# A change to a kernel

A Trainium2 kernel in raw Bass. Each change is traced through the code before it is run; then its result is given, and at the end why.

## The inputs

From the reference program:

~~~python
kernel_name = 'mk_flamingo_gated_d1_seqx_r2_9a48d0'
~~~

The reference program's inputs, by name, type and shape:

~~~text
x: float32 [16, 224, 512]
ctx_1024: float32 [16, 750, 512]
g_xattn: float32 [1]
g_ffn: float32 [1]
L0_ffn_gate_w: float32 [512, 8]
L0_ffn_w1: float32 [8, 512, 256]
L0_ffn_w2: float32 [8, 256, 512]
L0_ffn_w3: float32 [8, 512, 256]
~~~

## The kernel

This version passes the check below. Parts that the changes do not touch are left out, as marked.

~~~python
import concourse.bass as bass
from concourse import mybir
from contextlib import ExitStack
import numpy as np
F32 = mybir.dt.float32
F16 = mybir.dt.float16
I32 = mybir.dt.int32
U32 = mybir.dt.uint32
ALU = mybir.AluOpType
ACT = mybir.ActivationFunctionType
AX = mybir.AxisListType
B, S, D = 16, 224, 512
C = 750
E, HID, TOPK = 8, 256, 2
T = B * S
EPS = 1e-5
X_BITS = 10
TOP = 15
BIAS, MANT = 127, 23
HID_BITS = TOP - 2 * ((D - 1).bit_length() + TOP)
PARTS = ((0, 0), (0, 1), (1, 0))
A_BITS = -(D - 1).bit_length()
E_MIN = BIAS - 127 + TOP
P = 128
TT = S // 2
CR, NC = 125, 6
NQ = NC // 2
CS = CR + 1
KD = D // P
KH = HID // P
EB = T // P
TRASH = E * EB
NB = (T * TOPK) // P + E - 1
PEEL = 3
AHEAD = 2
NBM = NB + AHEAD
RING = 6
assert (NB - AHEAD - 1) % RING == 0
def hold(eng, sem, value):
    eng.wait_ge(sem, value)
    eng.nop(nofuse=True)
def later(i, n):
    return not isinstance(i, int) or i >= n
class Seq:
    def __init__(self, eng, sem, base=0):
        self.eng, self.sem, self.base, self.n = eng, sem, base, 0
    def done(self, ins):
        self.n += 1
        return ins.then_inc(self.sem, 1)
    def hold(self):
        hold(self.eng, self.sem, self.base + self.n)
    def settle(self):
        self.eng.wait_ge(self.sem, self.base + self.n)
def build(nc, x, ctx, g_xattn, g_ffn, gate_w, w1, w2, w3, out):
    xf_dram = nc.dram_tensor("xf_rows", (T + P, D), F32).ap()
    table = nc.dram_tensor("route_table", ((TRASH + 1) * P, 2), I32).ap()
    st = ExitStack()
    with st:
        def sb(name, shape, dt=F32):
            return st.enter_context(nc.sbuf_tensor(name, shape, dt))
        def ps(name, shape, dt=F32):
            return st.enter_context(nc.psum_tensor(name, shape, dt))
        def sem(name):
            return st.enter_context(nc.semaphore(name))
        w13 = sb("w13", [P, E * KD * 2 * 2 * HID], F16)
        w2s = sb("w2s", [P, E * KH * 2 * D], F16)
        w_raw = sb("w_raw", [P, KD * HID])
        w_max = sb("w_max", [P, 1])
        w_gmax = sb("w_gmax", [P, 1])
        w_exp = sb("w_exp", [P, 1], I32)
        w_expf = sb("w_expf", [P, 1])
        w_s = sb("w_s", [P, 1], I32)
        w_inv = sb("w_inv", [P, 3, E], I32)
        w1_s = sb("w1_s", [P, E])
        q_tmp = sb("q_tmp", [P, 2, E])
        Q = sb("Q", [P, E * 3])
# ... lines 77 to 84 left out
        tok = sb("tok", [TT, 2])
# ... lines 86 to 89 left out
        ctx_raw = sb("ctx_raw", [P, NC, D])
        ctx_part = [[sb(f"ctx_part{u}{h}", [CR, NC, D], F16) for h in range(2)] for u in range(2)]
        ctxT_buf = [sb(f"ctxT{u}", [P, 2 * KD * NC * CS], F16) for u in range(2)]
        ctxT = [b[:, :].rearrange("p (g c) -> p g c", g=2 * KD) for b in ctxT_buf]
        ctx_max = sb("ctx_max", [P, 1])
        ctx_gmax = sb("ctx_gmax", [P, 1])
        ctx_exp = sb("ctx_exp", [P, 1], I32)
        ctx_expf = sb("ctx_expf", [P, 1])
        ctx_s = [sb(f"ctx_s{u}", [P, 1], I32) for u in range(2)]
        ctx_inv = sb("ctx_inv", [P, 1], I32)
# ... lines 100 to 111 left out
        mv1 = sb("mv1", [TT, 2, 2])
# ... lines 113 to 120 left out
        M = sb("M", [TT, 2, E])
        R = sb("R", [TT, 2, E])
        dl = sb("dl", [TT, 2, E])
        ex = sb("ex", [TT, 2, E])
        sm = sb("sm", [TT, 2])
        rs = sb("rs", [TT, 2])
        pos_e = sb("pos_e", [TT, 2, E])
        pos_o = sb("pos_o", [TT, 2, TOPK, E])
        pos_f = sb("pos_f", [TT, 2 * TOPK])
        pos_i = [sb(f"pos_i{u}", [TT, 2 * TOPK], I32) for u in range(2)]
        route = [sb(f"route{u}", [TT, 2, TOPK, 2], I32) for u in range(2)]
# ... lines 132 to 151 left out
        bank = [ps(f"bank{n}", [P, 512]) for n in range(8)]
# ... lines 153 to 158 left out
        pool_seq = sem("pool_seq")
        dve_seq = sem("dve_seq")
        tanh_ready = sem("tanh_ready")
        table_ready = sem("table_ready")
        x_loaded = [sem(f"x_loaded{u}") for u in range(2)]
        ctx_loaded = [sem(f"ctx_loaded{q}") for q in range(NQ)]
        ctx_max_ready, ctx_gmax_ready, ctx_scaled = (sem(n) for n in ("ctx_max_ready", "ctx_gmax_ready", "ctx_scaled"))
        ctx_high, ctx_split = sem("ctx_high"), sem("ctx_split")
        a_high, a_split, xn_high = sem("a_high"), sem("a_split"), sem("xn_high")
        w_loaded, w_max_ready, w_gmax_ready, w_scaled = (sem(n) for n in ("w_loaded", "w_max_ready", "w_gmax_ready", "w_scaled"))
        w_high, w_split, q_ready, cols_ready = (sem(n) for n in ("w_high", "w_split", "q_ready", "cols_ready"))
        ctxT_made, ctxT_ready = sem("ctxT_made"), sem("ctxT_ready")
        h_made, a_ready, attn_part = sem("h_made"), sem("a_ready"), sem("attn_part")
# ... lines 172 to 174 left out
        mv1_ready, mv2_ready, rstd1_ready, rstd2_ready = (sem(n) for n in ("mv1_ready", "mv2_ready", "rstd1_ready", "rstd2_ready"))
        logits_made, mask_ready, rank_made, pos_read = (sem(n) for n in ("logits_made", "mask_ready", "rank_made", "pos_read"))
        dl_ready, ex_ready = sem("dl_ready"), sem("ex_ready")
        route_ready = sem("route_ready")
# ... lines 179 to 190 left out
        added = sem("added")
        def batches(eng, body, seq=None, steps=0):
            for i in range(PEEL):
                body(i, i % 2, i // 2)
            pairs = (B - 1 - PEEL) // 2
            with eng.Fori(0, pairs) as it:
                if seq:
                    total, seq.base, seq.n = seq.base + seq.n, it * steps + (seq.base + seq.n), 0
                body(it * 2 + PEEL, PEEL % 2, it + PEEL // 2)
                body(it * 2 + (PEEL + 1), (PEEL + 1) % 2, it + (PEEL + 1) // 2)
                if seq:
                    assert seq.n == steps, seq.n
            if seq:
                seq.base, seq.n = total + pairs * steps, 0
            body(B - 1, (B - 1) % 2, (B - 1) // 2)
        def weight_at(kind, e, part):
            if kind == 2:
                return w2s[:, bass.ds(e * (KH * 2 * D), KH * 2 * D)].rearrange("p (k h n) -> p k h n", k=KH, h=2)[:, :, part, :]
            return w13[:, bass.ds(e * (KD * 4 * HID), KD * 4 * HID)].rearrange("p (k h n) -> p k h n", k=KD, h=2)[:, :, part, kind * HID:(kind + 1) * HID]
        def first_matrix(body, i, u, h):
            if not later(i, 1):
                body(0, 2, E - 1)
            elif u:
                body(h * 3 + 1, 0, h)
            else:
                body(h * 3, 2, h - 1)
        def second_matrix(body, i, u, h):
            if u:
                body(h * 3 + 2, 1, h)
# ... lines 220 to 228 left out
            def load_x(i, u):
                sp.dma_start(x_sb[u][:, :, :], x[bass.ds(i * S, S), :].rearrange("(t p) d -> p t d", p=TT)).then_inc(x_loaded[u], 16)
            def load_ctx(i, q):
                sp.dma_start(ctx_raw[0:CR, 2 * q:2 * q + 2, :],
                             ctx[bass.ds(i * C + 2 * q * CR, 2 * CR), :].rearrange("(c p) d -> p c d", p=CR)).then_inc(ctx_loaded[q], 16)
# ... lines 234 to 253 left out
            def store_rows(j):
                sp.wait_ge(x2_ready, j * 2 + 2)
                sp.dma_start(out[bass.ds(j * S, S), :].rearrange("(t p) d -> p t d", p=TT), x2[:, :, :]).then_inc(x2_stored, 16)
            def store_norm(j):
                sp.wait_ge(xf_ready, j * 2 + 2)
                sp.dma_start(xf_dram[bass.ds(j * S, S), :].rearrange("(t p) d -> p t d", p=TT), xf[:, :, :]).then_inc(xf_stored, 16)
            def step(i, u, h, load_two=True):
                last = isinstance(i, int) and i == B - 1
                if later(i, 1):
                    store_rows(i - 1)
                    if not last:
                        load_x(i + 1, 1 - u)
                    store_norm(i - 1)
                if load_two:
                    for q in range(NQ - 1):
                        sp.wait_ge(ctx_split, i * NQ + (NQ + q + 1))
                        load_ctx(i + 2, q)
                second_matrix(load_weight, i, u, h)
                if load_two:
                    sp.wait_ge(ctx_split, i * NQ + 2 * NQ)
                    load_ctx(i + 2, NQ - 1)
                if not last:
                    first_matrix(load_weight, i + 1, 1 - u, h + u)
# ... lines 277 to 305 left out
        def _(pool):
# ... lines 307 to 319 left out
            seq.done(g.iota(init_i, pattern=[[1, TRASH + 1]], base=0, channel_multiplier=TRASH + 1))
            seq.done(g.memset(init_t[:, :, :], 0))
            seq.hold()
            seq.done(g.memset(ctx_max[:, :], 0.0))
            seq.done(g.affine_select(out=ident[:, :], in_=ident[:, :], compare_op=ALU.not_equal, fill=1.0, base=0, pattern=[[-1, P]], channel_multiplier=1))
            seq.done(g.affine_select(out=lower[:, :], in_=lower[:, :], compare_op=ALU.is_gt, fill=0.0, base=0, pattern=[[1, TT]], channel_multiplier=-1))
            seq.hold()
            seq.done(g.tensor_copy(ident16[:, :], ident[:, :]))
            def inv_std(mv, at, ready, out_ready, n):
                hold(pool, ready, n)
                seq.done(g.tensor_scalar(ve[:, at:at + 2], mv[:, :, 1], EPS, None, ALU.add))
                seq.hold()
                g.tensor_tensor(rstd[:, at:at + 2], ve[:, at:at + 2], neg_half[:, at:at + 2], ALU.pow).then_inc(out_ready, 1)
            def max_over_partitions(dst, src, ready, out_ready, n):
                hold(pool, ready, n)
                g.partition_all_reduce(dst, src, P, bass.bass_isa.ReduceOp.max).then_inc(out_ready, 1)
            def weight_max(n, kind, e):
                max_over_partitions(w_gmax[:, :], w_max[:, :], w_max_ready, w_gmax_ready, n + 1)
            def exps(j):
                hold(pool, dl_ready, j + 1)
                g.tensor_tensor(ex[:, :, :].rearrange("p t e -> p (t e)"), euler[:, :], dl[:, :, :].rearrange("p t e -> p (t e)"), ALU.pow).then_inc(ex_ready, 1)
            def send_routes(j, v):
                hold(pool, route_ready, j + 1)
                for t in range(2):
                    for k in range(TOPK):
                        m = t * TOPK + k
                        g.indirect_dma_start(out=table, out_offset=bass.IndirectOffsetOnAxis(ap=pos_i[v][:, m:m + 1], axis=0),
                                             in_=route[v][:, t, k, :], in_offset=None).then_inc(routed[v], 16)
            max_over_partitions(ctx_gmax[:, :], ctx_max[:, :], ctx_max_ready, ctx_gmax_ready, 1)
            inv_std(mv1, 0, mv1_ready, rstd1_ready, 1)
            pool.wait_ge(table_ready, 48)
            def step(i, u, h):
                last = isinstance(i, int) and i == B - 1
                if later(i, 1):
                    inv_std(mv2, 2, mv2_ready, rstd2_ready, i)
                if later(i, 2):
                    send_routes(i - 2, u)
                first_matrix(weight_max, i, u, h)
                if not last:
                    max_over_partitions(ctx_gmax[:, :], ctx_max[:, :], ctx_max_ready, ctx_gmax_ready, i + 2)
                    inv_std(mv1, 0, mv1_ready, rstd1_ready, i + 2)
                second_matrix(weight_max, i, u, h)
                if later(i, 1):
                    exps(i - 1)
            batches(pool, step, seq, 4)
            inv_std(mv2, 2, mv2_ready, rstd2_ready, B)
            send_routes(B - 2, (B - 2) % 2)
            exps(B - 1)
            send_routes(B - 1, (B - 1) % 2)
            pool.wait_ge(phase2, 1)
            for v in range(2):
                pool.wait_ge(routed[v], 16 * 2 * TOPK * B // 2)
            def gather(b, n, lap):
                hold(pool, meta_loaded[n], lap * 16 + 16)
                g.indirect_dma_start(out=xg[n % 2], out_offset=None, in_=xf_dram,
                                     in_offset=bass.IndirectOffsetOnAxis(ap=meta[n][:, 0:1], axis=0)).then_inc(gathered[n % 2], 16)
            def scatter(b, n):
                pool.wait_ge(y_ready, b + 1)
                if not (isinstance(b, int) and b == 0):
                    hold(pool, added, b * 16)
                g.indirect_dma_start(out=out, out_offset=bass.IndirectOffsetOnAxis(ap=meta[n][:, 0:1], axis=0),
                                     in_=y_sb[n % 2], in_offset=None, compute_op=ALU.add).then_inc(added, 16)
            for b in range(AHEAD):
                gather(b, b, 0)
# ... lines 384 to 394 left out
        def _(act):
            a = nc.scalar
            act.wait_ge(small_loaded, 48)
            a.activation(g_tanh[:, :], g_raw[:, :], ACT.Tanh).then_inc(tanh_ready, 1)
            def ctx_high_part(i, u, q):
                if q == 0:
                    hold(act, ctx_scaled, i + 1)
                    if later(i, 2):
                        act.wait_ge(attn_part, i * NQ - NQ)
                c = slice(2 * q, 2 * q + 2)
                a.activation(ctx_part[u][0][:, c, :], ctx_raw[0:CR, c, :], ACT.Copy, scale=ctx_s[u][0:CR, :].bitcast(F32)).then_inc(ctx_high, 1)
            def ctxT_out(i, u, c):
                act.wait_ge(ctxT_made, i * NC + c + 1)
                a.activation(ctxT[u][:, :, c * CS:c * CS + CR], T_half[c % 2], ACT.Copy).then_inc(ctxT_ready, 1)
            def gelu(i, u, q):
                n, m = i * NQ + q, (u + q) % 2
                act.wait_ge(h_made, n + 1)
                if later(i, 1) or q == 2:
                    act.wait_ge(a_split, n - 1)
                a.activation(a_f[m][:, :], H_ps[m][0:CR, 0:2 * S], ACT.Gelu_apprx_tanh, scale=h_s[u][0:CR, :]).then_inc(a_ready, 1)
                act.wait_ge(a_ready, n + 1)
                if later(i, 1):
                    act.wait_ge(attn_part, n + 1 - NQ)
                a.activation(a_part[0][:, 2 * q:2 * q + 2, :].rearrange("p c s -> p (c s)"), a_f[m][:, :], ACT.Copy, scale=a_s[u][0:CR, :]).then_inc(a_high, 1)
            def xfT_out(idx, t):
                act.wait_ge(small_made, idx + 1)
                a.activation(xfT[:, t, :, :], X_ps[:, 0:KD * TT].rearrange("p (k r) -> p k r", k=KD), ACT.Copy).then_inc(small_ready, 1)
            def xnT_high(idx, u, t):
                act.wait_ge(small_made, idx + 1)
                a.activation(xnT[u][:, 0, :, t * TT:(t + 1) * TT], X_ps[:, 0:KD * TT].rearrange("p (k r) -> p k r", k=KD), ACT.Copy, scale=2.0 ** X_BITS).then_inc(xn_high, 1)
            def weight_high(n, kind, e):
                hold(act, w_scaled, n + 1)
                a.activation(weight_at(kind, e, 0), w_raw[:, :].rearrange("p (k n) -> p k n", k=(KD, KD, KH)[kind]), ACT.Copy, scale=w_s[:, :].bitcast(F32)).then_inc(w_high, 1)
            for q in range(NQ):
                ctx_high_part(0, 0, q)
            for c in range(NC):
                ctxT_out(0, 0, c)
            for t in range(2):
                xnT_high(t, 0, t)
            act.wait_ge(table_ready, 48)
            def step(i, u, h):
                last = isinstance(i, int) and i == B - 1
                gelu(i, u, 0)
                gelu(i, u, 1)
                if later(i, 1):
                    xfT_out(i * 4, 0)
                gelu(i, u, 2)
                if later(i, 1):
                    xfT_out(i * 4 + 1, 1)
                if not last:
                    ctx_high_part(i + 1, 1 - u, 0)
                    ctx_high_part(i + 1, 1 - u, 1)
                first_matrix(weight_high, i, u, h)
                if not last:
                    for c in range(2):
                        ctxT_out(i + 1, 1 - u, c)
                    ctx_high_part(i + 1, 1 - u, 2)
                    for t in range(2):
                        xnT_high(i * 4 + 2 + t, 1 - u, t)
                    for c in range(2, NC):
                        ctxT_out(i + 1, 1 - u, c)
                second_matrix(weight_high, i, u, h)
            batches(act, step)
            for t in range(2):
                xfT_out((B - 1) * 4 + 2 + t, t)
            def rows_high(b, u):
                act.wait_ge(xgT_made, b + 1)
                a.activation(xgT[u][0], T_ps[u][:, :], ACT.Copy, scale=2.0 ** X_BITS).then_inc(xgT_high, 1)
            def hid_high(b):
                act.wait_ge(hhT_made, b + 1)
                a.activation(hhT[0], bank[6][:, 0:KH * P], ACT.Copy).then_inc(hhT_high, 1)
            rows_high(0, 0)
            def y_out(b, u):
                act.wait_ge(y_made, b + 1)
                if not (isinstance(b, int) and b < 2):
                    act.wait_ge(added, (b - 1) * 16)
                a.activation(y_sb[u], O_ps[u][:, :], ACT.Copy, scale=cols[u][:, 1:2]).then_inc(y_ready, 1)
            def step2(b, n, lap):
# ... lines 473 to 475 left out
                rows_high(b + 1, 1 - u)
                act.wait_ge(cols_ready, b + 1)
                act.wait_ge(up_made, b + 1)
                if not first_:
                    act.wait_ge(hh_ready, b)
# ... lines 481 to 487 left out
        def _(dve):
            v = nc.vector
            seq = Seq(dve, dve_seq)
            dve.wait_ge(pool_seq, POOL_START)
            seq.done(v.tensor_scalar(init_i, init_i, P - 1, None, ALU.bitwise_and))
            seq.settle()
            v.tensor_scalar(init_t[:, :, 0], init_i, float(T), None, ALU.add).then_inc(consts, 1)
            def norm_stats(src, mv, ready):
                for t in range(2):
                    seq.done(v.bn_stats(stats[:, t, :], src[:, t, :]))
                seq.hold()
                for t in range(2):
                    last = v.bn_aggr(mv[:, t, :], stats[:, t, :])
                    if t == 0:
                        seq.done(last)
                last.then_inc(ready, 1)
            def scale_from(gmax, exp, expf, inv, s):
                seq.done(v.tensor_scalar(exp, gmax.bitcast(I32), MANT, None, ALU.logical_shift_right))
                seq.settle()
                seq.done(v.tensor_scalar(expf, exp, float(E_MIN), float(1 << MANT), ALU.max, ALU.mult))
                seq.settle()
                seq.done(v.tensor_scalar(inv, expf, float((TOP - 1) << MANT), None, ALU.subtract))
                return v.tensor_scalar(s, expf, -1.0, float((2 * BIAS + TOP - 1) << MANT), ALU.mult, ALU.add)
            def context_max(i):
                for q in range(NQ):
                    dve.wait_ge(ctx_loaded[q], i * 16 + 16)
                v.tensor_reduce(ctx_max[0:CR, :], ctx_raw[0:CR, :, :], AX.XY, ALU.max, apply_absolute_value=True).then_inc(ctx_max_ready, 1)
            def context_scale(i, u):
                dve.wait_ge(ctx_gmax_ready, i + 1)
                seq.done(scale_from(ctx_gmax[:, :], ctx_exp[:, :], ctx_expf[:, :], ctx_inv[:, :], ctx_s[u][:, :]))
                seq.settle()
                inv = ctx_inv[:, :].bitcast(F32)
                seq.done(v.tensor_scalar(a_s[u][:, :], ctx_s[u][:, :].bitcast(F32), 2.0 ** A_BITS, None, ALU.mult))
                seq.done(v.tensor_scalar(o_s[u][:, :], inv, inv, g_tanh[:, 0:1], ALU.mult, ALU.mult))
                seq.settle()
                seq.done(v.tensor_scalar(o_s[u][:, :], o_s[u][:, :], 2.0 ** -A_BITS, None, ALU.mult))
                seq.settle()
                v.tensor_scalar(h_s[u][:, :], inv, 2.0 ** -X_BITS, None, ALU.mult).then_inc(ctx_scaled, 1)
            def context_low(i, u, q):
                dve.wait_ge(ctx_high, i * NQ + q + 1)
                c = slice(2 * q, 2 * q + 2)
                v.scalar_tensor_tensor(ctx_part[u][1][:, c, :], ctx_raw[0:CR, c, :], ctx_s[u][0:CR, :].bitcast(F32), ctx_part[u][0][:, c, :],
                                       ALU.mult, ALU.subtract).then_inc(ctx_split, 1)
            def a_low(i, u, q):
                m = (u + q) % 2
                dve.wait_ge(a_high, i * NQ + q + 1)
                c = slice(2 * q, 2 * q + 2)
                high, low = (a_part[h][:, c, :].rearrange("p c s -> p (c s)") for h in range(2))
                v.scalar_tensor_tensor(low, a_f[m][:, :], a_s[u][0:CR, :], high, ALU.mult, ALU.subtract).then_inc(a_split, 1)
            def stats1(i, u, n_x):
                dve.wait_ge(x_loaded[u], n_x)
                norm_stats(x_sb[u], mv1, mv1_ready)
            def norm1(i, u):
                dve.wait_ge(mv1_ready, i + 1)
                dve.wait_ge(rstd1_ready, i + 1)
                if later(i, 1):
                    dve.wait_ge(small_made, i * 4 - 4 if later(i, 2) else 2)
                for t in range(2):
                    v.tensor_scalar(xn[:, t, :], x_sb[u][:, t, :], mv1[:, t, 0:1], rstd[:, t:t + 1], ALU.subtract, ALU.mult).then_inc(xn_ready, 1)
            def xnT_low(i, idx, u, t):
                dve.wait_ge(xn_high, i * 2 + t + 1)
                src = X_ps[:, 0:KD * TT].rearrange("p (k r) -> p k r", k=KD)
                high, low = (xnT[u][:, h, :, t * TT:(t + 1) * TT] for h in range(2))
                v.scalar_tensor_tensor(low, src, 2.0 ** X_BITS, high, ALU.mult, ALU.subtract).then_inc(small_ready, 1)
            def residual(j, u):
                dve.wait_ge(attn_part, j * NQ + NQ)
                if later(j, 1):
                    dve.wait_ge(x2_stored, j * 16)
                for t in range(2):
                    v.scalar_tensor_tensor(x2[:, t, :], O_ps[t][0:TT, :], o_s[u][0:TT, :], x_sb[u][:, t, :], ALU.mult, ALU.add).then_inc(x2_ready, 1)
                dve.wait_ge(x2_ready, j * 2 + 2)
                norm_stats(x2, mv2, mv2_ready)
            def norm2(j):
                dve.wait_ge(mv2_ready, j + 1)
                dve.wait_ge(rstd2_ready, j + 1)
                if later(j, 1):
                    dve.wait_ge(xf_stored, j * 16)
                    dve.wait_ge(small_made, j * 4 + 2)
                for t in range(2):
                    v.tensor_scalar(xf[:, t, :], x2[:, t, :], mv2[:, t, 0:1], rstd[:, 2 + t:3 + t], ALU.subtract, ALU.mult).then_inc(xf_ready, 1)
            def route_top(j):
                dve.wait_ge(logits_made, j + 1)
                seq.done(v.tensor_copy(lg[:, :, :].rearrange("p t e -> p (t e)"), lg_ps))
                seq.hold()
                for t in range(2):
                    seq.done(v.max(mx[:, t, :], lg[:, t, :]))
                seq.hold()
                for t in range(2):
                    seq.done(v.max_index(ix[:, t, :], mx[:, t, :], lg[:, t, :]))
                for t in range(2):
                    ins = v.tensor_scalar(dl[:, t, :], mx[:, t, :], mx[:, t, 0:1], None, ALU.subtract)
                    if t == 0:
                        seq.done(ins)
                ins.then_inc(dl_ready, 1)
                seq.settle()
                seq.done(v.tensor_copy(ixf[:, :, :], ix[:, :, 0:TOPK]))
                seq.settle()
                for t in range(2):
                    for k in range(TOPK):
                        seq.done(v.tensor_scalar(oh[:, t, k, :], iota_e[:, :], ixf[:, t, k:k + 1], None, ALU.is_equal))
                seq.settle()
                seq.done(v.tensor_tensor(M[:, :, :], oh[:, :, 0, :], oh[:, :, 1, :], ALU.add))
                seq.settle()
                v.tensor_tensor(R[:, 1, :], R[:, 0, :], M[:, 0, :], ALU.add).then_inc(mask_ready, 1)
            def route_scores(j, u, hj):
                dve.wait_ge(ex_ready, j + 1)
                seq.done(v.reduce_sum(sm[:, :], ex[:, :, :], AX.X))
                seq.settle()
                seq.done(v.reciprocal(rs[:, :], sm[:, :]))
                if later(j, 2):
                    dve.wait_ge(routed[u], hj * (16 * 2 * TOPK))
                for k in range(TOPK):
                    seq.done(v.tensor_copy(route[u][:, :, k, 0], tok[:, :]))
                seq.settle()
                for t in range(2):
                    seq.done(v.tensor_scalar(route[u][:, t, :, 1].bitcast(F32), ex[:, t, 0:TOPK], rs[:, t:t + 1], None, ALU.mult))
                seq.done(v.tensor_scalar(tok[:, :], tok[:, :], float(S), None, ALU.add))
            def route_pos(j, u):
                dve.wait_ge(rank_made, j + 1)
                seq.done(v.tensor_tensor(R[:, 0, :], R[:, 1, :], M[:, 1, :], ALU.add))
                for t in range(2):
                    ins = v.tensor_tensor(pos_e[:, t, :], rk_ps[:, t * E:(t + 1) * E], ebase[:, :], ALU.add)
                    if t == 0:
                        seq.done(ins)
                ins.then_inc(pos_read, 1)
                dve.wait_ge(pos_read, j + 1)
                seq.settle()
                for k in range(TOPK):
                    seq.done(v.tensor_tensor(pos_o[:, :, k, :], pos_e[:, :, :], oh[:, :, k, :], ALU.mult))
                seq.settle()
                seq.done(v.reduce_sum(pos_f[:, :], pos_o[:, :, :, :].rearrange("p t k e -> p (t k) e"), AX.X))
                seq.settle()
                v.tensor_copy(pos_i[u][:, :], pos_f[:, :]).then_inc(route_ready, 1)
            def weight_max(n, kind, e):
                dve.wait_ge(w_loaded, n * 16 + 16)
                v.tensor_reduce(w_max[:, :], w_raw[:, :], AX.X, ALU.max, apply_absolute_value=True).then_inc(w_max_ready, 1)
            def weight_scale(n, kind, e):
                dve.wait_ge(w_gmax_ready, n + 1)
                scale_from(w_gmax[:, :], w_exp[:, :], w_expf[:, :], w_inv[:, kind, bass.ds(e, 1)], w_s[:, :]).then_inc(w_scaled, 1)
                if kind == 0:
                    dve.wait_ge(w_scaled, n + 1)
                    seq.done(v.tensor_copy(w1_s[:, bass.ds(e, 1)], w_s[:, :].bitcast(F32)))
            def weight_low(n, kind, e):
                dve.wait_ge(w_high, n + 1)
                part = [weight_at(kind, e, h) for h in range(2)]
                v.scalar_tensor_tensor(part[1], w_raw[:, :].rearrange("p (k n) -> p k n", k=(KD, KD, KH)[kind]), w_s[:, :].bitcast(F32), part[0],
                                       ALU.mult, ALU.subtract).then_inc(w_split, 1)
            dve.wait_ge(tanh_ready, 1)
            context_max(0)
            stats1(0, 0, 16)
            context_scale(0, 0)
            context_low(0, 0, 0)
# ... lines 640 to 644 left out
            def step(i, u, h):
                last = isinstance(i, int) and i == B - 1
                j, w = i - 1, 1 - u
                if later(i, 1):
                    residual(j, w)
                a_low(i, u, 0)
                if later(i, 1):
                    norm2(j)
                if later(i, 2):
                    route_pos(i - 2, u)
                first_matrix(weight_max, i, u, h)
                if not last:
                    context_max(i + 1)
                a_low(i, u, 1)
                if not last:
                    stats1(i + 1, w, (h + u) * 16 + 16)
                    context_scale(i + 1, w)
                first_matrix(weight_scale, i, u, h)
                a_low(i, u, 2)
                if not last:
                    context_low(i + 1, w, 0)
                    norm1(i + 1, w)
                    context_low(i + 1, w, 1)
                first_matrix(weight_low, i, u, h)
                if not last:
                    xnT_low(i + 1, i * 4 + 2, w, 0)
                    context_low(i + 1, w, 2)
                    xnT_low(i + 1, i * 4 + 3, w, 1)
                second_matrix(weight_max, i, u, h)
                if later(i, 1):
                    route_top(j)
                second_matrix(weight_scale, i, u, h)
                if later(i, 1):
                    route_scores(j, w, h if u else h - 1)
                second_matrix(weight_low, i, u, h)
            batches(dve, step, seq, DVE_STEPS)
            residual(B - 1, 1)
            norm2(B - 1)
            route_pos(B - 2, 0)
            route_top(B - 1)
            route_scores(B - 1, 1, (B - 1) // 2)
            route_pos(B - 1, 1)
            def one(ins):
                seq.done(ins)
                seq.settle()
# ... lines 690 to 716 left out
            def rows_low(b, u):
                dve.wait_ge(xgT_high, b + 1)
                v.scalar_tensor_tensor(xgT[u][1], T_ps[u][:, :], 2.0 ** X_BITS, xgT[u][0], ALU.mult, ALU.subtract).then_inc(xgT_ready, 1)
# ... lines 720 to 742 left out
        def _(pe):
            t_ = nc.tensor
            pe.wait_ge(pool_seq, POOL_START)
            def trans_ctx(i, u, c):
                n = i * NC + c
                pe.wait_ge(ctx_split, i * NQ + c // 2 + 1)
                if later(i, 1) or c >= 2:
                    pe.wait_ge(ctxT_ready, n - 1)
                for h in range(2):
                    for k in range(KD):
                        ins = t_.transpose(T_half[c % 2][:, h * KD + k, :], ctx_part[u][h][:, c, k * P:(k + 1) * P], ident16[0:CR, 0:CR])
                ins.then_inc(ctxT_made, 1)
# ... lines 755 to 760 left out
            def scores(i, u, q):
                n, m = i * NQ + q, (u + q) % 2
                if q == 0:
                    pe.wait_ge(small_ready, i * 4 if later(i, 1) else 2)
                pe.wait_ge(ctxT_ready, i * NC + 2 * q + 2)
                if later(i, 1) or q == 2:
                    pe.wait_ge(a_ready, n - 1)
                for c in (2 * q, 2 * q + 1):
                    dst = H_ps[m][0:CR, (c % 2) * S:(c % 2 + 1) * S]
                    for j, (k, (hc, hx)) in enumerate((k, part) for k in range(KD) for part in PARTS):
                        ins = t_.matmul(dst, ctxT[u][:, hc * KD + k, c * CS:c * CS + CR], xnT[u][:, hx, k, :], start=j == 0, stop=j == KD * len(PARTS) - 1)
                ins.then_inc(h_made, 1)
            def attend(i, u, q):
                pe.wait_ge(a_split, i * NQ + q + 1)
                if q == 0 and later(i, 1):
                    pe.wait_ge(x2_ready, i * 2)
                for c in (2 * q, 2 * q + 1):
                    for t in range(2):
                        for ha, hc in PARTS:
                            ins = t_.matmul(O_ps[t][0:TT, :], a_part[ha][:, c, t * TT:(t + 1) * TT], ctx_part[u][hc][:, c, :],
                                            start=c == 0 and (ha, hc) == PARTS[0], stop=c == NC - 1 and (ha, hc) == PARTS[-1])
                ins.then_inc(attn_part, 1)
            def rows_norm2(j, idx, t):
                pe.wait_ge(xf_ready, j * 2 + t + 1)
                small_trans(idx, xf[:, t, :])
            def rows_norm1(i, idx, t):
                pe.wait_ge(xn_ready, i * 2 + t + 1)
                small_trans(idx, xn[:, t, :])
            def logits(j):
                pe.wait_ge(small_ready, 4 * B if isinstance(j, int) and j == B - 1 else j * 4 + 6)
                if later(j, 1):
                    pe.wait_ge(pos_read, j)
                for t in range(2):
                    for k in range(KD):
                        ins = t_.matmul(lg_ps[:, t * E:(t + 1) * E], xfT[:, t, k, :], gate[:, k, :], start=k == 0, stop=k == KD - 1)
                ins.then_inc(logits_made, 1)
            def rank(j):
                pe.wait_ge(mask_ready, j + 1)
                t_.matmul(rk_ps, lower[:, :], M[:, :, :].rearrange("p t e -> p (t e)"), start=True, stop=False)
                t_.matmul(rk_ps, ones[:, 0:TT], R[:, :, :].rearrange("p t e -> p (t e)"), start=False, stop=True).then_inc(rank_made, 1)
            pe.wait_ge(small_loaded, 48)
            for c in range(NC):
                trans_ctx(0, 0, c)
            for t in range(2):
                rows_norm1(0, t, t)
            def step(i, u, h):
                last = isinstance(i, int) and i == B - 1
                scores(i, u, 0)
                if later(i, 2):
                    rank(i - 2)
                scores(i, u, 1)
                attend(i, u, 0)
                if later(i, 1):
                    rows_norm2(i - 1, i * 4, 0)
                scores(i, u, 2)
                if later(i, 1):
                    rows_norm2(i - 1, i * 4 + 1, 1)
                attend(i, u, 1)
                if not last:
                    for c in range(2):
                        trans_ctx(i + 1, 1 - u, c)
                if later(i, 1):
                    logits(i - 1)
                if not last:
                    rows_norm1(i + 1, i * 4 + 2, 0)
                attend(i, u, 2)
                if not last:
                    rows_norm1(i + 1, i * 4 + 3, 1)
                    for c in range(2, NC):
                        trans_ctx(i + 1, 1 - u, c)
# ... lines 831 to 835 left out
            rank(B - 1)
            pe.wait_ge(route_ready, B)
            t_.matmul(cnt_ps, ones[:, :], R[:, 0, :], start=True, stop=True).then_inc(counts_made, 1)
            pe.wait_ge(w_split, 3 * E)
            pe.wait_ge(map_ready, 1)
            def trans_rows(b, u, n_g, first_):
                pe.wait_ge(gathered[u], n_g)
                if not first_:
                    pe.wait_ge(xgT_ready, b - 1)
# ... lines 845 to 871 left out
            def expert(b):
                return pe.value_load(bmap[0:1, 0, bass.ds(b, 1)], min_val=0, max_val=E - 1)
# ... lines 874 to 890 left out
DVE_STEPS = 84
POOL_START = 17
_INS = ['x', 'ctx_1024', 'g_xattn', 'g_ffn', 'L0_ffn_gate_w', 'L0_ffn_w1', 'L0_ffn_w2', 'L0_ffn_w3']
def kernel(**inputs):
# ... lines 895 to 898 left out
    for name in _INS:
# ... lines 900 to 903 left out
        args.append(nc.dram_tensor(f"in_{name}", a.shape, mybir.dt.from_np(a.dtype), kind="ExternalInput").ap())
    args.append(nc.dram_tensor("out_rows", (T + P, D), F32, kind="ExternalOutput").ap())
# ... lines 906 to 909 left out
~~~

## The check

Each version is built for the chip and then run in the instruction-level simulator with its race detector on. The run must end, and the outputs must be finite and agree with the reference within bounds. A version can fail by a data race, a semaphore race, a deadlock, NaN or inf, wrong values, a read of memory that it has not written, or a refusal by the build. The simulator fills memory that was never written with NaN and refuses most reads of bytes that still belong to an earlier tile.

## Change 1, to the kernel above

~~~diff
--- before.py
+++ after.py
@@ -20,7 +20,7 @@
 HID_BITS = TOP - 2 * ((D - 1).bit_length() + TOP)
 PARTS = ((0, 0), (0, 1), (1, 0))
 A_BITS = -(D - 1).bit_length()
-E_MIN = BIAS - 127 + TOP
+ROOT = (BIAS + 1) // 2
 P = 128
 TT = S // 2
 CR, NC = 125, 6
@@ -65,8 +65,8 @@
         w13 = sb("w13", [P, E * KD * 2 * 2 * HID], F16)
         w2s = sb("w2s", [P, E * KH * 2 * D], F16)
         w_raw = sb("w_raw", [P, KD * HID])
-        w_max = sb("w_max", [P, 1])
-        w_gmax = sb("w_gmax", [P, 1])
+        w_sum = sb("w_sum", [P, 1])
+        w_gsum = sb("w_gsum", [P, 1])
         w_exp = sb("w_exp", [P, 1], I32)
         w_expf = sb("w_expf", [P, 1])
         w_s = sb("w_s", [P, 1], I32)
@@ -91,8 +91,8 @@
         ctx_part = [[sb(f"ctx_part{u}{h}", [CR, NC, D], F16) for h in range(2)] for u in range(2)]
         ctxT_buf = [sb(f"ctxT{u}", [P, 2 * KD * NC * CS], F16) for u in range(2)]
         ctxT = [b[:, :].rearrange("p (g c) -> p g c", g=2 * KD) for b in ctxT_buf]
-        ctx_max = sb("ctx_max", [P, 1])
-        ctx_gmax = sb("ctx_gmax", [P, 1])
+        ctx_sum = sb("ctx_sum", [P, 1])
+        ctx_gsum = sb("ctx_gsum", [P, 1])
         ctx_exp = sb("ctx_exp", [P, 1], I32)
         ctx_expf = sb("ctx_expf", [P, 1])
         ctx_s = [sb(f"ctx_s{u}", [P, 1], I32) for u in range(2)]
@@ -162,10 +162,10 @@
         table_ready = sem("table_ready")
         x_loaded = [sem(f"x_loaded{u}") for u in range(2)]
         ctx_loaded = [sem(f"ctx_loaded{q}") for q in range(NQ)]
-        ctx_max_ready, ctx_gmax_ready, ctx_scaled = (sem(n) for n in ("ctx_max_ready", "ctx_gmax_ready", "ctx_scaled"))
+        ctx_sum_ready, ctx_gsum_ready, ctx_scaled = (sem(n) for n in ("ctx_sum_ready", "ctx_gsum_ready", "ctx_scaled"))
         ctx_high, ctx_split = sem("ctx_high"), sem("ctx_split")
         a_high, a_split, xn_high = sem("a_high"), sem("a_split"), sem("xn_high")
-        w_loaded, w_max_ready, w_gmax_ready, w_scaled = (sem(n) for n in ("w_loaded", "w_max_ready", "w_gmax_ready", "w_scaled"))
+        w_loaded, w_sum_ready, w_gsum_ready, w_scaled = (sem(n) for n in ("w_loaded", "w_sum_ready", "w_gsum_ready", "w_scaled"))
         w_high, w_split, q_ready, cols_ready = (sem(n) for n in ("w_high", "w_split", "q_ready", "cols_ready"))
         ctxT_made, ctxT_ready = sem("ctxT_made"), sem("ctxT_ready")
         h_made, a_ready, attn_part = sem("h_made"), sem("a_ready"), sem("attn_part")
@@ -320,7 +320,7 @@
             seq.done(g.iota(init_i, pattern=[[1, TRASH + 1]], base=0, channel_multiplier=TRASH + 1))
             seq.done(g.memset(init_t[:, :, :], 0))
             seq.hold()
-            seq.done(g.memset(ctx_max[:, :], 0.0))
+            seq.done(g.memset(ctx_sum[:, :], 0.0))
             seq.done(g.affine_select(out=ident[:, :], in_=ident[:, :], compare_op=ALU.not_equal, fill=1.0, base=0, pattern=[[-1, P]], channel_multiplier=1))
             seq.done(g.affine_select(out=lower[:, :], in_=lower[:, :], compare_op=ALU.is_gt, fill=0.0, base=0, pattern=[[1, TT]], channel_multiplier=-1))
             seq.hold()
@@ -333,8 +333,8 @@
             def max_over_partitions(dst, src, ready, out_ready, n):
                 hold(pool, ready, n)
                 g.partition_all_reduce(dst, src, P, bass.bass_isa.ReduceOp.max).then_inc(out_ready, 1)
-            def weight_max(n, kind, e):
-                max_over_partitions(w_gmax[:, :], w_max[:, :], w_max_ready, w_gmax_ready, n + 1)
+            def weight_sum(n, kind, e):
+                max_over_partitions(w_gsum[:, :], w_sum[:, :], w_sum_ready, w_gsum_ready, n + 1)
             def exps(j):
                 hold(pool, dl_ready, j + 1)
                 g.tensor_tensor(ex[:, :, :].rearrange("p t e -> p (t e)"), euler[:, :], dl[:, :, :].rearrange("p t e -> p (t e)"), ALU.pow).then_inc(ex_ready, 1)
@@ -345,27 +345,28 @@
                         m = t * TOPK + k
                         g.indirect_dma_start(out=table, out_offset=bass.IndirectOffsetOnAxis(ap=pos_i[v][:, m:m + 1], axis=0),
                                              in_=route[v][:, t, k, :], in_offset=None).then_inc(routed[v], 16)
-            max_over_partitions(ctx_gmax[:, :], ctx_max[:, :], ctx_max_ready, ctx_gmax_ready, 1)
+            max_over_partitions(ctx_gsum[:, :], ctx_sum[:, :], ctx_sum_ready, ctx_gsum_ready, 1)
             inv_std(mv1, 0, mv1_ready, rstd1_ready, 1)
             pool.wait_ge(table_ready, 48)
             def step(i, u, h):
                 last = isinstance(i, int) and i == B - 1
+                if not last:
+                    max_over_partitions(ctx_gsum[:, :], ctx_sum[:, :], ctx_sum_ready, ctx_gsum_ready, i + 2)
                 if later(i, 1):
                     inv_std(mv2, 2, mv2_ready, rstd2_ready, i)
+                first_matrix(weight_sum, i, u, h)
+                if later(i, 2):
+                    exps(i - 2)
+                if not last:
+                    inv_std(mv1, 0, mv1_ready, rstd1_ready, i + 2)
+                second_matrix(weight_sum, i, u, h)
                 if later(i, 2):
                     send_routes(i - 2, u)
-                first_matrix(weight_max, i, u, h)
-                if not last:
-                    max_over_partitions(ctx_gmax[:, :], ctx_max[:, :], ctx_max_ready, ctx_gmax_ready, i + 2)
-                    inv_std(mv1, 0, mv1_ready, rstd1_ready, i + 2)
-                second_matrix(weight_max, i, u, h)
-                if later(i, 1):
-                    exps(i - 1)
             batches(pool, step, seq, 4)
             inv_std(mv2, 2, mv2_ready, rstd2_ready, B)
-            send_routes(B - 2, (B - 2) % 2)
-            exps(B - 1)
-            send_routes(B - 1, (B - 1) % 2)
+            for j in (B - 2, B - 1):
+                exps(j)
+                send_routes(j, j % 2)
             pool.wait_ge(phase2, 1)
             for v in range(2):
                 pool.wait_ge(routed[v], 16 * 2 * TOPK * B // 2)
@@ -396,11 +397,20 @@
             a = nc.scalar
             act.wait_ge(small_loaded, 48)
             a.activation(g_tanh[:, :], g_raw[:, :], ACT.Tanh).then_inc(tanh_ready, 1)
+            def ctx_squares(i, u):
+                for q in range(NQ):
+                    hold(act, ctx_loaded[q], i * 16 + 16)
+                if later(i, 2):
+                    hold(act, attn_part, i * NQ - NQ)
+                a.activation(ctx_part[u][0][:, :, :], ctx_raw[0:CR, :, :], ACT.Square, accum_out=ctx_sum[0:CR, :]).then_inc(ctx_sum_ready, 1)
+            def weight_squares(n, kind, e):
+                hold(act, w_loaded, n * 16 + 16)
+                a.activation(weight_at(kind, e, 0), w_raw[:, :].rearrange("p (k n) -> p k n", k=(KD, KD, KH)[kind]), ACT.Square,
+                             accum_out=w_sum[:, :]).then_inc(w_sum_ready, 1)
             def ctx_high_part(i, u, q):
                 if q == 0:
                     hold(act, ctx_scaled, i + 1)
-                    if later(i, 2):
-                        act.wait_ge(attn_part, i * NQ - NQ)
+                    hold(act, ctx_sum_ready, i + 1)
                 c = slice(2 * q, 2 * q + 2)
                 a.activation(ctx_part[u][0][:, c, :], ctx_raw[0:CR, c, :], ACT.Copy, scale=ctx_s[u][0:CR, :].bitcast(F32)).then_inc(ctx_high, 1)
             def ctxT_out(i, u, c):
@@ -424,7 +434,10 @@
                 a.activation(xnT[u][:, 0, :, t * TT:(t + 1) * TT], X_ps[:, 0:KD * TT].rearrange("p (k r) -> p k r", k=KD), ACT.Copy, scale=2.0 ** X_BITS).then_inc(xn_high, 1)
             def weight_high(n, kind, e):
                 hold(act, w_scaled, n + 1)
+                hold(act, w_sum_ready, n + 1)
                 a.activation(weight_at(kind, e, 0), w_raw[:, :].rearrange("p (k n) -> p k n", k=(KD, KD, KH)[kind]), ACT.Copy, scale=w_s[:, :].bitcast(F32)).then_inc(w_high, 1)
+            act.wait_ge(pool_seq, POOL_START)
+            ctx_squares(0, 0)
             for q in range(NQ):
                 ctx_high_part(0, 0, q)
             for c in range(NC):
@@ -434,16 +447,19 @@
             act.wait_ge(table_ready, 48)
             def step(i, u, h):
                 last = isinstance(i, int) and i == B - 1
+                if not last:
+                    ctx_squares(i + 1, 1 - u)
+                first_matrix(weight_squares, i, u, h)
                 gelu(i, u, 0)
                 gelu(i, u, 1)
+                if not last:
+                    ctx_high_part(i + 1, 1 - u, 0)
+                gelu(i, u, 2)
+                if not last:
+                    ctx_high_part(i + 1, 1 - u, 1)
                 if later(i, 1):
-                    xfT_out(i * 4, 0)
-                gelu(i, u, 2)
-                if later(i, 1):
-                    xfT_out(i * 4 + 1, 1)
-                if not last:
-                    ctx_high_part(i + 1, 1 - u, 0)
-                    ctx_high_part(i + 1, 1 - u, 1)
+                    for t in range(2):
+                        xfT_out(i * 4 + t, t)
                 first_matrix(weight_high, i, u, h)
                 if not last:
                     for c in range(2):
@@ -451,6 +467,8 @@
                     ctx_high_part(i + 1, 1 - u, 2)
                     for t in range(2):
                         xnT_high(i * 4 + 2 + t, 1 - u, t)
+                second_matrix(weight_squares, i, u, h)
+                if not last:
                     for c in range(2, NC):
                         ctxT_out(i + 1, 1 - u, c)
                 second_matrix(weight_high, i, u, h)
@@ -502,19 +520,15 @@
                         seq.done(last)
                 last.then_inc(ready, 1)
             def scale_from(gmax, exp, expf, inv, s):
-                seq.done(v.tensor_scalar(exp, gmax.bitcast(I32), MANT, None, ALU.logical_shift_right))
-                seq.settle()
-                seq.done(v.tensor_scalar(expf, exp, float(E_MIN), float(1 << MANT), ALU.max, ALU.mult))
+                seq.done(v.tensor_scalar(exp, gmax.bitcast(I32), MANT + 1, None, ALU.logical_shift_right))
+                seq.settle()
+                seq.done(v.tensor_scalar(expf, exp, float(ROOT), float(1 << MANT), ALU.add, ALU.mult))
                 seq.settle()
                 seq.done(v.tensor_scalar(inv, expf, float((TOP - 1) << MANT), None, ALU.subtract))
                 return v.tensor_scalar(s, expf, -1.0, float((2 * BIAS + TOP - 1) << MANT), ALU.mult, ALU.add)
-            def context_max(i):
-                for q in range(NQ):
-                    dve.wait_ge(ctx_loaded[q], i * 16 + 16)
-                v.tensor_reduce(ctx_max[0:CR, :], ctx_raw[0:CR, :, :], AX.XY, ALU.max, apply_absolute_value=True).then_inc(ctx_max_ready, 1)
             def context_scale(i, u):
-                dve.wait_ge(ctx_gmax_ready, i + 1)
-                seq.done(scale_from(ctx_gmax[:, :], ctx_exp[:, :], ctx_expf[:, :], ctx_inv[:, :], ctx_s[u][:, :]))
+                dve.wait_ge(ctx_gsum_ready, i + 1)
+                seq.done(scale_from(ctx_gsum[:, :], ctx_exp[:, :], ctx_expf[:, :], ctx_inv[:, :], ctx_s[u][:, :]))
                 seq.settle()
                 inv = ctx_inv[:, :].bitcast(F32)
                 seq.done(v.tensor_scalar(a_s[u][:, :], ctx_s[u][:, :].bitcast(F32), 2.0 ** A_BITS, None, ALU.mult))
@@ -555,6 +569,7 @@
                     dve.wait_ge(x2_stored, j * 16)
                 for t in range(2):
                     v.scalar_tensor_tensor(x2[:, t, :], O_ps[t][0:TT, :], o_s[u][0:TT, :], x_sb[u][:, t, :], ALU.mult, ALU.add).then_inc(x2_ready, 1)
+            def stats2(j):
                 dve.wait_ge(x2_ready, j * 2 + 2)
                 norm_stats(x2, mv2, mv2_ready)
             def norm2(j):
@@ -618,12 +633,9 @@
                 seq.done(v.reduce_sum(pos_f[:, :], pos_o[:, :, :, :].rearrange("p t k e -> p (t k) e"), AX.X))
                 seq.settle()
                 v.tensor_copy(pos_i[u][:, :], pos_f[:, :]).then_inc(route_ready, 1)
-            def weight_max(n, kind, e):
-                dve.wait_ge(w_loaded, n * 16 + 16)
-                v.tensor_reduce(w_max[:, :], w_raw[:, :], AX.X, ALU.max, apply_absolute_value=True).then_inc(w_max_ready, 1)
             def weight_scale(n, kind, e):
-                dve.wait_ge(w_gmax_ready, n + 1)
-                scale_from(w_gmax[:, :], w_exp[:, :], w_expf[:, :], w_inv[:, kind, bass.ds(e, 1)], w_s[:, :]).then_inc(w_scaled, 1)
+                dve.wait_ge(w_gsum_ready, n + 1)
+                scale_from(w_gsum[:, :], w_exp[:, :], w_expf[:, :], w_inv[:, kind, bass.ds(e, 1)], w_s[:, :]).then_inc(w_scaled, 1)
                 if kind == 0:
                     dve.wait_ge(w_scaled, n + 1)
                     seq.done(v.tensor_copy(w1_s[:, bass.ds(e, 1)], w_s[:, :].bitcast(F32)))
@@ -633,7 +645,6 @@
                 v.scalar_tensor_tensor(part[1], w_raw[:, :].rearrange("p (k n) -> p k n", k=(KD, KD, KH)[kind]), w_s[:, :].bitcast(F32), part[0],
                                        ALU.mult, ALU.subtract).then_inc(w_split, 1)
             dve.wait_ge(tanh_ready, 1)
-            context_max(0)
             stats1(0, 0, 16)
             context_scale(0, 0)
             context_low(0, 0, 0)
@@ -647,39 +658,39 @@
                 j, w = i - 1, 1 - u
                 if later(i, 1):
                     residual(j, w)
+                    stats2(j)
+                if later(i, 2):
+                    route_top(i - 2)
+                if not last:
+                    context_scale(i + 1, w)
+                first_matrix(weight_scale, i, u, h)
                 a_low(i, u, 0)
                 if later(i, 1):
                     norm2(j)
+                a_low(i, u, 1)
+                if not last:
+                    stats1(i + 1, w, (h + u) * 16 + 16)
+                    context_low(i + 1, w, 0)
+                a_low(i, u, 2)
+                if not last:
+                    context_low(i + 1, w, 1)
+                    norm1(i + 1, w)
+                first_matrix(weight_low, i, u, h)
+                if not last:
+                    context_low(i + 1, w, 2)
+                    for t in range(2):
+                        xnT_low(i + 1, i * 4 + 2 + t, w, t)
+                second_matrix(weight_scale, i, u, h)
                 if later(i, 2):
+                    route_scores(i - 2, u, h - 1)
                     route_pos(i - 2, u)
-                first_matrix(weight_max, i, u, h)
-                if not last:
-                    context_max(i + 1)
-                a_low(i, u, 1)
-                if not last:
-                    stats1(i + 1, w, (h + u) * 16 + 16)
-                    context_scale(i + 1, w)
-                first_matrix(weight_scale, i, u, h)
-                a_low(i, u, 2)
-                if not last:
-                    context_low(i + 1, w, 0)
-                    norm1(i + 1, w)
-                    context_low(i + 1, w, 1)
-                first_matrix(weight_low, i, u, h)
-                if not last:
-                    xnT_low(i + 1, i * 4 + 2, w, 0)
-                    context_low(i + 1, w, 2)
-                    xnT_low(i + 1, i * 4 + 3, w, 1)
-                second_matrix(weight_max, i, u, h)
-                if later(i, 1):
-                    route_top(j)
-                second_matrix(weight_scale, i, u, h)
-                if later(i, 1):
-                    route_scores(j, w, h if u else h - 1)
                 second_matrix(weight_low, i, u, h)
             batches(dve, step, seq, DVE_STEPS)
             residual(B - 1, 1)
+            stats2(B - 1)
+            route_top(B - 2)
             norm2(B - 1)
+            route_scores(B - 2, 0, (B - 2) // 2)
             route_pos(B - 2, 0)
             route_top(B - 1)
             route_scores(B - 1, 1, (B - 1) // 2)
@@ -789,13 +800,15 @@
             def logits(j):
                 pe.wait_ge(small_ready, 4 * B if isinstance(j, int) and j == B - 1 else j * 4 + 6)
                 if later(j, 1):
-                    pe.wait_ge(pos_read, j)
+                    pe.wait_ge(mask_ready, j)
                 for t in range(2):
                     for k in range(KD):
                         ins = t_.matmul(lg_ps[:, t * E:(t + 1) * E], xfT[:, t, k, :], gate[:, k, :], start=k == 0, stop=k == KD - 1)
                 ins.then_inc(logits_made, 1)
             def rank(j):
                 pe.wait_ge(mask_ready, j + 1)
+                if later(j, 1):
+                    pe.wait_ge(pos_read, j)
                 t_.matmul(rk_ps, lower[:, :], M[:, :, :].rearrange("p t e -> p (t e)"), start=True, stop=False)
                 t_.matmul(rk_ps, ones[:, 0:TT], R[:, :, :].rearrange("p t e -> p (t e)"), start=False, stop=True).then_inc(rank_made, 1)
             pe.wait_ge(small_loaded, 48)
@@ -806,16 +819,16 @@
             def step(i, u, h):
                 last = isinstance(i, int) and i == B - 1
                 scores(i, u, 0)
+                scores(i, u, 1)
+                attend(i, u, 0)
                 if later(i, 2):
                     rank(i - 2)
-                scores(i, u, 1)
-                attend(i, u, 0)
+                scores(i, u, 2)
                 if later(i, 1):
                     rows_norm2(i - 1, i * 4, 0)
-                scores(i, u, 2)
+                attend(i, u, 1)
                 if later(i, 1):
                     rows_norm2(i - 1, i * 4 + 1, 1)
-                attend(i, u, 1)
                 if not last:
                     for c in range(2):
                         trans_ctx(i + 1, 1 - u, c)
~~~

### Trace

1. Hunks in order.
- `E_MIN` is replaced by `ROOT = 64`.
- `w_max/w_gmax`, `ctx_max/ctx_gmax` and their semaphores are renamed to `*_sum/*_gsum`. Shapes are unchanged.
- Pool: the memset is renamed. The step order becomes ctx gsum, inv_std mv2, first weight, `exps(i-2)`, inv_std mv1, second weight, `send_routes(i-2)`. The tail loops over j = 14, 15.
- ACT: new `ctx_squares` and `weight_squares` (Square with `accum_out`) write fp16 `ctx_part[u][0]` and `weight_at(kind,e,0)`. New holds on `*_sum_ready`, a `pool_seq` wait, and a reordered step.
- DVE: `scale_from` halves the exponent. The max reductions are removed, `stats2` is split off, and the step is reordered, with `route_scores(i - 2, u, h - 1)`.
- PE: `logits` waits on `mask_ready`, `rank` waits on `pos_read`, and the step is reordered.

2. Step counts. DVE `seq.done` calls per batch are unchanged: both removed reductions used `then_inc` on their own semaphores. `DVE_STEPS = 84` holds. Pool has two `inv_std` per step, 4 per pair, matching `batches(pool, step, seq, 4)`.

3. Scale arithmetic. With biased exponent E = 127+e of the sum, `E>>1` + 64 = 127 + floor((e+1)/2). The largest magnitude is at most sqrt(sum) < 2^((e+1)/2) ≤ 2^(floor((e+1)/2)+1/2). The scaled value is below 2^14.5, inside fp16. The scale is smaller than before by about sqrt(3072) ≈ 2^6 for ctx, which costs some low-part precision only.

4. Does the Square output overflow? It lands in fp16 and overflows when |value| exceeds 256. The input draw is not printed. The bytes are overwritten by `ctx_high_part` and `weight_high` before PE reads them. This is possible only for large inputs. Partitions 125–127 of `ctx_sum` come from the pool memset, ordered by `act.wait_ge(pool_seq, POOL_START)`. Whether `accum_out` restarts on each instruction, the Trainium skill does not say.

5. `ctx_squares(i+1)` overwriting `ctx_part[1-u][0]`.
- The last reader is `attend(i-1)`. The hold is `attn_part >= (i+1)*3-3 = 3i`, which is all of batch i-1.
- The `ctx_sum` reader, pool's reduce of batch i, precedes `ctx_gsum_ready`, then `ctx_scaled` i+1, which ACT held in `ctx_high_part(i,·,0)`. The same chain via `w_scaled` covers `w_sum`.
- `ctx_gsum` is rewritten only after `ctx_sum_ready` i+2, which follows `ctx_scaled` i+1. Both overwrites are ordered.

6. `context_scale(i+1, w)` now runs at the top of DVE step i and writes `h_s[w]`, `a_s[w]` and `o_s[w]`.
- ACT's readers are the `gelu(i-1)` activations. `a_low(i-1, ·, 2)` waited on `a_high` for the last of them in the previous step.
- `o_s[w]` is read by `residual(j, w)`, and `stats2` waits on `x2_ready >= 2j+2` before the write. Closed.

7. Deadlock check, step i. ACT `ctx_squares(i+1)` needs `ctx_loaded` from SP step i-1, which needs `ctx_split` of batch i from DVE step i-1. `weight_squares` needs `first_matrix(load_weight, i)` at the end of SP step i-1. That in turn follows SP's second load of step i-1. `load_weight` is left out. Pool's gsum needs only `ctx_sum_ready`. Pool `exps(i-2)` needs `route_top(i-2)`, which is early in DVE step i and needs `logits(i-2)` from PE step i-1. PE `logits(i-1)` waits on `mask_ready >= i-1`, given by `route_top(i-2)`. `rank(i-2)` waits on `pos_read >= i-2`, given in DVE step i-1. ACT `xfT_out` follows PE `rows_norm2`, which needs `norm2`, which needs pool `inv_std(mv2)` and `stats2`. No cycle appears in the printed lines.

8. The `xfT` overwrite by `xfT_out(i*4)` against `logits(i-2)`. It waits on `small_made` from a later PE instruction, and matmuls complete in program order according to the Trainium skill, "TensorE: Matmul & The Clock Gate". `small_trans` is left out.

9. `M`, `R`, `oh`, `dl`, `ex`.
- `route_top(j)` rewrites `M` and `R[:,1]`. Its readers were `rank(j-1)` and `route_pos(j-1)`, which run in step j+1, and `route_pos` waits on `rank_made` and settles.
- `ex` is rewritten by `exps(j)` after `dl_ready` j+1, which follows `route_scores(j-1)` and its settles.
- In the tail, the order is `route_top(14)`, scores, pos, then `route_top(15)`. This is consistent.

10. The `routed` wait. `route_scores(j, u, hj)` has `if later(j, 2): dve.wait_ge(routed[u], hj * 64)`. It must show that the scatter of batch j-2 from `route[u]` and `pos_i[u]` has finished, which is `routed[u] >= (j//2)*64`. In step i, j = i-2 and h = i//2, so j//2 = h-1.
- i=4: h=2, j=2, wait 64. That is batch 0's four DMAs. Correct.
- i=5: h=2, j=3, wait 64 on `routed[1]`, which is batch 1. Correct.
- i=15: h=7, j=13, wait 384, which is batches 1..11. Correct.
- Tail: j=14 waits 448 and j=15 waits 448. Both are correct.

11. The peel boundary. `PEEL = 3`, so i=3 is the first loop trip, with symbolic index `it*2+3`, u=1 and h = `it + 1`. Here j is symbolic, so `later` is true and the wait is `routed[1] >= it*64 = 0` at it=0. It passes trivially, which is right for batch 1.
- `ctx_squares(i+1)` is peeled for i+1 = 1 (no hold), 2 (hold 3) and 3 (hold 6).
- `rank(1)` at i=3 waits on `pos_read >= 1`, given in step 2.
- `logits(0)` has no wait on `mask_ready`, and `logits(1)` waits on `mask_ready >= 1`, given at the start of DVE step 2.

12. PSUM sharing of `lg_ps` and `rk_ps`. Their definitions are left out.
- Before the change, `logits(j)` waited on `pos_read >= j` although it writes only `lg_ps`. That wait also implied `route_top(j-1)` and so guarded both regions.
- Now `logits(i-1)` in PE step i has no printed order against `route_pos(i-2)`, which reads `rk_ps` late in DVE step i. Is it ordered indirectly? `route_pos` follows `xnT_low(i+1,·,·,0)`, which waits on `xn_high`. That follows `small_made` for `rows_norm1(i+1, ·, 0)`, which PE issues after `logits(i-1)`. The read is therefore ordered after the logits write.
- `rank(i-2)` waits on `mask_ready` i-1, which comes after the `lg_ps` copy of the same batch.
- `route_top(i-1)` reads `lg_ps` in step i+1, and `rank(i-1)` follows it.
- If both regions share a bank, a `start=True` clears bits only, so the `rk_ps` data survives (Trainium skill, "PSUM — Partial Sum Buffer"). No engine pair overlaps here.
- In the tail, `logits(15)` against `route_pos(14)` reading `rk_ps` has no such chain printed. `logits(15)` waits on `mask_ready >= 15` and `small_ready >= 64`, and `route_pos(14)` waits on `rank_made >= 15`. The PE tail order is left out. If `rank(14)` precedes `logits(15)` and the bank is shared, this is a bank conflict.

13. `x_sb[1-u]` reload in SP follows `x2_ready`, as before. `mv1` is rewritten by `stats1` after `norm1` of the prior step, with waits in between.

14. Weighing. The counts, peel values and `routed` values all agree, and no cycle was found. The riskiest new access is the Square into `ctx_part[u][0]`. It is closed by `hold(act, attn_part, i * NQ - NQ)` before it and `hold(act, ctx_sum_ready, i + 1)` after it. The remaining risks are the tail bank question of step 12, fp16 overflow of the squares, and the behaviour of `accum_out`. None is certain from the printed lines. The forecast is a pass.

Verdict before the run: it passes the check (chance of passing: 57 in 100).

### Result

The version failed with a data race.

~~~text
PsumBankConflict: PSUM bank conflict (core 0): DVE READ(bank7) and the earlier PE WRITE(bank7) both use PSUM bank 7, partitions 0-31, and nothing orders them: the earlier instruction is PE instruction #2880 and engine DVE is only synchronized with PE instructions through #2872.
Prior Instruction I-4596 :  PE Matmult out=[dt.float32@bank7_set+8:[[512, 112], [1, 8]]] in=[dt.float32@gate_set+24:[[32, 128], [1, 8]], dt.float32@xfT_set+784:[[896, 128], [1, 112]]] start_tensor_calc=False stop_tensor_calc=True tile_size=(128, 128) tile_position=(0, 0)  update:S[logits_made]++1
Current Instruction I-2654 : DVE TensorTensor out=[dt.float32@pos_e_set:[[16, 112], [1, 8]]] in=[dt.float32@bank7_set+64:[[512, 112], [1, 8]], dt.float32@ebase_set:[[8, 112], [1, 8]]] op=AluOpType.add  update:S[dve_seq]++1
~~~

## Trying a fix

PE #2880, the update on `logits_made`, writes `lg_ps` in bank 7 while `route_pos` adds `rk_ps` into `pos_e`; DVE is ordered only through PE #2872. Counting PE instructions, batch by batch, makes #2873 to #2880 `logits(14)` in step 15, so the read is `route_pos(13)`. Step 12's chain through `xnT_low` is absent there: that call stands under `if not last`. The tail has the same gap at `route_pos(14)` against `logits(15)`. Replacing `pos_read` with `mask_ready` in `logits` exposed both. Restoring it would deadlock: in steps before the last, `route_pos(i-2)` follows `xnT_low(i+1)`, whose transposes follow `logits(i-1)`. The read must instead wait for `logits(j+1)`: `logits_made` at `j + 2`, capped at `B`, since `route_pos(15)` has no later logits.

~~~diff
--- before.py
+++ after.py
@@ -620,4 +620,5 @@
             def route_pos(j, u):
                 dve.wait_ge(rank_made, j + 1)
+                dve.wait_ge(logits_made, B if isinstance(j, int) and j == B - 1 else j + 2)
                 seq.done(v.tensor_tensor(R[:, 0, :], R[:, 1, :], M[:, 1, :], ALU.add))
                 for t in range(2):
~~~

The wait puts each `rk_ps` read after the next logits; the following logits needs a later `mask_ready`, and the following rank needs `pos_read`, so neither can overlap the read. `logits(14)` and `logits(15)` need only norms and masks issued before the wait. The tail is safe from deadlock if `rank(14)` likely precedes `logits(15)`, as the old `pos_read` wait required. `DVE_STEPS` is unchanged. A hidden fault after step 15 remains possible, but a pass is likely. Chance of passing: 84 in 100.

The patched version passed the check.

In the patched run the race detector reported no unordered access and the run ended without a deadlock; the patched version was not run on a chip. It cures the fault and keeps the change: `route_pos(13)` and `route_pos(14)` give up running beside the next logits. The count to #2880 guesses at the left-out `small_trans`, four transposes a call. "need only norms and masks" is false: `logits` also waits on `small_ready`, which needs ACT's `xfT_out`. The PE tail stands in left-out lines that the change does not touch; its order follows from the first kernel, where `logits(15)` waited for `route_pos(14)`, which itself waits for `rank(14)`.

## Why change 1 failed

The Trainium skill, "PSUM — Partial Sum Buffer", gives the rule: two engines on one bank and quadrant collide even at disjoint columns, with an error status and mostly wrong reads. A run on the chip would be harmed whenever the two overlap.

Before the change, `pe.wait_ge(pos_read, j)` held each `logits(j)` until `route_pos(j-1)` had read `rk_ps`, on the last trip as on the others.

The trace in hindsight. Step 12 asked the right question and closed it too widely: "The read is therefore ordered after the logits write." It never ran i = 15, where `route_pos(i - 2, u)` and `logits(i - 1)` still run without the chain. "No engine pair overlaps here" is false for that step.

Step 14 then ranked the bank question as a tail risk only. Step 3 gives the loss of scale as about sqrt(3072); that is roughly its upper bound, reached only when all values have the same magnitude, and it has no bearing on the fault.

The second suspicion, `logits(15)` against `route_pos(14)`, is not what the count points to, and no run shows it alone. The patched version closes it with the same wait, at `logits_made >= 16`.

To carry over. When a change removes a direct wait between two engines' accesses, reads or writes, to a possibly shared PSUM bank and quadrant, and an indirect chain is taken to replace it, check each link against `if not last` and `later` guards on the first and last trips, and in the code after the loop.
